# A change to a kernel

A Trainium2 kernel in raw Bass. Each change is traced through the code before it is run; then its result is given, and at the end why.

## The inputs

The reference program's inputs, by name, type and shape:

~~~text
L0_attn_x: float32 [4, 2048, 256]
L0_attn_wq: float32 [256, 256]
L0_attn_bq: float32 [256]
L0_attn_wk: float32 [256, 256]
L0_attn_bk: float32 [256]
L0_attn_wv: float32 [256, 256]
L0_attn_bv: float32 [256]
L0_attn_wo: float32 [256, 256]
L0_attn_bo: float32 [256]
L0_ffn_Wg: float32 [8, 256, 256]
L0_ffn_Wu: float32 [8, 256, 256]
L0_ffn_Wd: float32 [8, 256, 256]
L0_ffn_Wr: float32 [256, 8]
L0_ffn_temperature: float32 [1]
~~~

## The kernel

This version passes the check below. Parts that the changes do not touch are left out, as marked.

~~~python
import math
from contextlib import ExitStack
import concourse.bass as bass
from concourse import mybir
F32 = mybir.dt.float32
F32R = mybir.dt.float32r
BF16 = mybir.dt.bfloat16
ALU = mybir.AluOpType
ACT = mybir.ActivationFunctionType
AX_X = mybir.AxisListType.X
P = 128
B, S, D = 4, 2048, 256
H, HD = 16, 16
E, I = 8, 256
KT = D // P
TILE = 512
BLOCKS = TILE // P
TILES_B = S // TILE
TILES = B * TILES_B
G = 4
GROUPS_B = H // G
GROUPS = B * GROUPS_B
VW = 2 * HD
EPS = 1e-5
LOW = -3.0e38
def wait_apart(engine, sem, value, passed):
    engine.wait_ge(sem, value)
    engine.sem_inc(passed, 1)
class Tally:
    def __init__(self, sem, per_tile):
        self.sem, self.per_tile, self.count = sem, per_tile, 0
    def start(self):
        self.count = 0
    def up(self, instruction):
        instruction.then_inc(self.sem, 1)
        self.count += 1
    def wait(self, engine, tile):
        engine.wait_ge(self.sem, tile * self.per_tile + self.count)
    def end(self):
        assert self.count == self.per_tile, (self.count, self.per_tile)
def ln_variance(dve, chain, tile, passed, x, stats, moments, small, var_ready):
    for j in range(BLOCKS):
        chain.up(dve.bn_stats(stats[:, j, :], x[:, j, :]))
    wait_apart(dve, chain.sem, tile * chain.per_tile + chain.count, passed)
    for j in range(BLOCKS):
        chain.up(dve.bn_aggr(moments[:, j, :], stats[:, j, :]))
    chain.wait(dve, tile)
    dve.tensor_scalar(small[:, 0, :], moments[:, :, 1], EPS, None, ALU.add).then_inc(var_ready, 1)
# ... lines 49 to 62 left out
def ln_scale(dve, x, moments, small, xn, xn_ready):
    for j in range(BLOCKS):
        dve.tensor_scalar(xn[:, j, :], x[:, j, :], moments[:, j, 0:1], small[:, 2, j:j + 1],
                          ALU.subtract, ALU.mult).then_inc(xn_ready, 1)
LN_CHAIN = 4 + 4 + 5
def project(nc, ident, x_in, wq, bq, wk, bk, wv, bv, q_hi, q_lo, k_hi, k_lo, v_all):
    with ExitStack() as ctx:
        def sb(name, shape, dt=F32):
            return ctx.enter_context(nc.sbuf_tensor("pr_" + name, shape, dt))
        def sem(name):
            return ctx.enter_context(nc.semaphore("pr_" + name))
# ... lines 74 to 86 left out
        ps_T = [ctx.enter_context(nc.psum_tensor(f"pr_psT{m}", [P, TILE], F32)) for m in range(KT)]
        ps_qk = [ctx.enter_context(nc.psum_tensor(f"pr_psqk{m}", [P, TILE], F32)) for m in range(4)]
        ps_v = [ctx.enter_context(nc.psum_tensor(f"pr_psv{m}", [P, 2, D], F32)) for m in range(2)]
# ... lines 90 to 104 left out
        STORES = 4 + BLOCKS
        block = ctx.enter_context(nc.Block())
        @block.sync
        def _(sp):
            for n, w in enumerate((wq, wk, wv)):
                sp.dma_start(w_sb[:, n], w.rearrange("(k p) n -> p k n", p=P)).then_inc(consts, 16)
            for n, bias in enumerate((bq, bk)):
                sp.dma_start(bias_col[:, n], bias.rearrange("(k p) -> p k", p=P),
                             allow_slow_non_contiguous=True).then_inc(consts, 16)
            for n in range(2):
                sp.dma_start(bv_row[:, n], bv.rearrange("(a n) -> a n", a=1).to_broadcast([P, D])).then_inc(consts, 16)
            for k in range(2):
                sp.sem_inc(stored[k], 16 * STORES)
                sp.dma_start(x_t[k][:], x_in[k * TILE:(k + 1) * TILE, :].rearrange(
                    "(j p) d -> p j d", p=P)).then_inc(x_landed[k], 16)
            def store(b, t, j, k):
                sp.wait_ge(lo_ready, t * 4 + 4)
                sp.wait_ge(v_ready, t * 2 + 4)
                rows, cols = bass.ds(b * D, D), bass.ds(j * (2 * TILE) + k * TILE, TILE)
                for dram, tile, m in ((q_hi, qk_h, 0), (q_lo, qk_l, 0), (k_hi, qk_h, 2), (k_lo, qk_l, 2)):
                    sp.dma_start(dram[rows, cols].rearrange("(m p) n -> p m n", p=P),
                                 tile[k][:, m:m + 2].bitcast(F32)).then_inc(stored[k], 16)
                for i in range(BLOCKS):
                    sp.dma_start(
                        v_all[bass.ds(b * GROUPS_B, GROUPS_B),
                              bass.ds(j * (2 * TILE) + (k * TILE + i * P), P), :].rearrange("g p n -> p g n"),
                        v_t[k][:, i].rearrange("p (g h) n -> p g (h n)", h=G)).then_inc(stored[k], 16)
            def pair(b, j, load):
                for k in range(2):
                    t = b * TILES_B + j * 2 + k
                    if load:
                        sp.wait_ge(xn_ready, t * BLOCKS + BLOCKS)
                        sp.dma_start(x_t[k][:], x_in[bass.ds(b * S + j * (2 * TILE) + (k + 2) * TILE, TILE), :].rearrange(
                            "(j p) d -> p j d", p=P)).then_inc(x_landed[k], 16)
                    store(b, t, j, k)
            with sp.Fori(0, B - 1) as b:
                with sp.Fori(0, TILES_B // 2) as j:
                    pair(b, j, True)
            for j in range(TILES_B // 2):
                pair(B - 1, j, j < TILES_B // 2 - 1)
            for k in range(2):
                sp.wait_ge(stored[k], 16 * STORES * (TILES // 2 + 1))
        @block.gpsimd
        def _(pool):
            for k in range(2):
                pool.memset(v_t[k][:], 1.0).then_inc(ones, 1)
            with pool.Fori(0, B) as b:
                with pool.Fori(0, TILES_B // 2) as j:
                    for k in range(2):
                        t = b * TILES_B + j * 2 + k
                        n = b * (TILES_B // 2) + j
                        pool.wait_ge(stored[k], n * (16 * STORES) + 16 * STORES)
                        for m in range(4):
                            pool.wait_ge(hi_ready, t * 4 + m + 1)
                            pool.tensor_tensor(qk_l[k][:, m], qk_f[k][:, m], qk_h[k][:, m].bitcast(F32),
                                               ALU.subtract).then_inc(lo_ready, 1)
        @block.scalar
        def _(act):
            def root(t):
                act.wait_ge(var_ready, t + 1)
                act.activation(small[:, 1, :], small[:, 0, :], ACT.Sqrt).then_inc(std_ready, 1)
            def transposed(t, k):
                for m in range(KT):
                    act.wait_ge(xT_psum, t * KT + m + 1)
                    act.activation(xnT[k][:, m], ps_T[m][:], ACT.Identity).then_inc(xT_ready, 1)
            def with_bias(t, k, nth, after):
                act.wait_ge(stored[k], nth * (16 * STORES) + 16 * STORES)
                for m in range(4):
                    act.wait_ge(qk_psum, t * 4 + m + 1)
                    act.activation(qk_f[k][:, m], ps_qk[m][:], ACT.Identity,
                                   bias=bias_col[:, m // 2, m % 2:m % 2 + 1]).then_inc(qk_full, 1)
                    if m == 1 and after:
                        root(t + 1)
                if after:
                    transposed(t + 1, 1 - k)
            act.sem_inc(qk_full, 4)
            act.wait_ge(consts, 16 * 7)
            root(0)
            transposed(0, 0)
            with act.Fori(0, TILES // 2 - 1) as it:
                for k in range(2):
                    with_bias(it * 2 + k, k, it, True)
            for k in range(2):
                with_bias(TILES - 2 + k, k, TILES // 2 - 1, k == 0)
        @block.vector
        def _(dve):
            chain = Tally(chain_sem, LN_CHAIN)
            def normalise(t, k, nth):
                dve.wait_ge(x_landed[k], nth * 16 + 16)
                chain.start()
                ln_variance(dve, chain, t, passed, x_t[k], stats, moments, small, var_ready)
                ln_root(dve, chain, t, small, var_ready, std_ready)
                chain.end()
                ln_scale(dve, x_t[k], moments, small, xn[k], xn_ready)
            def tile(t, k, nth, after):
                if after:
                    normalise(t + 1, 1 - k, nth + k)
                dve.wait_ge(stored[k], nth * (16 * STORES) + 16 * STORES)
                for m in range(4):
                    dve.wait_ge(qk_full, t * 4 + m + 5)
                    dve.tensor_copy(qk_h[k][:, m], qk_f[k][:, m]).then_inc(hi_ready, 1)
                for m in range(2):
                    dve.wait_ge(v_psum, t * 2 + m + 1)
                    dve.tensor_tensor(
                        v_t[k][:, 2 * m:2 * m + 2, :, 0:HD].rearrange("p j h c -> p (j h) c"),
                        ps_v[m][:].rearrange("p j (h c) -> p (j h) c", c=HD),
                        bv_row[:].rearrange("p j (h c) -> p (j h) c", c=HD), ALU.add).then_inc(v_ready, 1)
            dve.sem_inc(v_ready, 2)
            dve.wait_ge(consts, 16 * 7)
            dve.wait_ge(ones, 2)
            normalise(0, 0, 0)
            with dve.Fori(0, TILES // 2 - 1) as it:
                for k in range(2):
                    tile(it * 2 + k, k, it, True)
            for k in range(2):
                tile(TILES - 2 + k, k, TILES // 2 - 1, k == 0)
        @block.tensor
        def _(pe):
            def transpose(t, k):
                pe.wait_ge(xn_ready, t * BLOCKS + BLOCKS)
                for m in range(KT):
                    for j in range(BLOCKS):
                        ins = pe.transpose(ps_T[m][:, j * P:(j + 1) * P], xn[k][:, j, m * P:(m + 1) * P], ident[:])
                    ins.then_inc(xT_psum, 1)
            def tile(t, k, after):
                pe.wait_ge(xT_ready, t * KT + KT)
                for m in range(4):
                    pe.wait_ge(qk_full, t * 4 + m + 1)
                    for c in range(KT):
                        ins = pe.matmul(ps_qk[m][:], w_sb[:, m // 2, c, (m % 2) * P:(m % 2 + 1) * P],
                                        xnT[k][:, c], start=(c == 0), stop=(c == KT - 1))
                    ins.then_inc(qk_psum, 1)
                if after:
                    transpose(t + 1, 1 - k)
                for m in range(2):
                    pe.wait_ge(v_ready, t * 2 + m + 1)
                    for j in range(2):
                        for c in range(KT):
                            ins = pe.matmul(ps_v[m][:, j], xnT[k][:, c, (2 * m + j) * P:(2 * m + j + 1) * P],
                                            w_sb[:, 2, c], start=(c == 0), stop=(c == KT - 1))
                    ins.then_inc(v_psum, 1)
            pe.wait_ge(consts, 16 * 7)
            transpose(0, 0)
            with pe.Fori(0, TILES // 2 - 1) as it:
                for k in range(2):
                    tile(it * 2 + k, k, True)
            tile(TILES - 2, 0, True)
            tile(TILES - 1, 1, False)
UNITS = [(j, kb, max(0, kb - BLOCKS * j) * P) for j in reversed(range(TILES_B)) for kb in range(BLOCKS * (j + 1))]
LAST = {max(u for u, x in enumerate(UNITS) if x[0] == j): j for j in range(TILES_B)}
NU = len(UNITS)
AHEAD = 2
RING = 4
QB = S // P
LATER = 4
EXTRA = 16
BANKS = 3
KMAX = P - 2
KSCORE = P
def max_items():
    items = []
    for j in reversed(range(TILES_B)):
        for h in range(0, G, 2):
            for head in (h, h + 1):
                items.append(("chunk", j, j, [(head, 3, 0, 4 * P)]))
                items.append(("chunk", j, j, [(head, 2, 0, 3 * P), (head, 0, 3 * P, P)]))
            pair = [(h, 1, 0, 2 * P), (h + 1, 1, 2 * P, 2 * P)]
            items += [("chunk", j, j, [x]) for x in pair] if (j, h) == (0, 0) else [("chunk", j, j, pair)]
        for c in reversed(range(j)):
            items += [("chunk", j, c, [(h, i, 0, TILE)]) for i in range(BLOCKS) for h in range(G)]
    for j in range(TILES_B):
        last = max(y for y, x in enumerate(items) if x[0] == "chunk" and x[1] == j)
        items.insert(min(last + 1 + LATER, len(items)), ("rows", j))
    return items
ITEMS = max_items()
NI = len(ITEMS)
EARLY = ITEMS.index(("rows", TILES_B - 1)) + 1 + EXTRA
LAST_CHUNK = {max(y for y, x in enumerate(ITEMS) if x[0] == "chunk" and x[1] == j): j for j in range(TILES_B)}
assert NI % BANKS == 0
RECIPROCALS = 20
def item_plan():
    items = [(0, y) for y in range(EARLY, NI)] + [(1, y) for y in range(EARLY)]
    def vector_time(y):
        return 900 if ITEMS[y][0] == "rows" else TILE + 120
    pieces = [w for u in UNITS for w in (2 * (TILE - u[2]), 2 * (TILE - u[2]), 4 * (TILE - u[2]))]
    whole, plan, at, done, spent = sum(vector_time(y) for _, y in items), [], 0, 0, 0
    for w in pieces:
        at += w
        piece = []
        while done < len(items) and spent <= whole * at / sum(pieces):
            piece.append(items[done])
            spent += vector_time(items[done][1])
            done += 1
        plan.append(piece)
    return plan
def sums(dram, n):
    return dram[bass.ds(n * G, G), :].rearrange("h (a n) -> (h a) n", n=G * S // P)
def attend(nc, ident, q_hi, q_lo, k_hi, k_lo, v_all, m_all, num_all, den_all, rec_all):
    with ExitStack() as ctx:
        def sb(name, shape, dt=F32):
            return ctx.enter_context(nc.sbuf_tensor("at_" + name, shape, dt))
        def sem(name):
            return ctx.enter_context(nc.semaphore("at_" + name))
        q_st = [sb(f"q{k}", [KSCORE, G, S], F32R) for k in range(2)]
        k_st = [sb(f"k{k}", [KSCORE, G, S], F32R) for k in range(2)]
        v_st = [sb(f"v{k}", [P, QB, G * VW]) for k in range(2)]
        probs = [sb(f"probs{r}", [P, G, TILE]) for r in range(RING)]
        mask = sb("mask", [P, P], BF16)
        ident16 = sb("ident16", [P, P], BF16)
        part = sb("part", [P, TILES_B, G, BLOCKS, TILES_B])
        row_max = sb("row_max", [P, G, BLOCKS])
        max_h = sb("max_h", [P, G * BLOCKS], F32R)
        neg_max = sb("neg_max", [P, TILES_B, 2, G * BLOCKS])
        max_rows = sb("max_rows", [P, P], F32R)
        o_sb = [sb(f"o{k}", [P, TILE]) for k in range(2)]
        den = sb("den", [P, G * S // P])
        ps_s = [ctx.enter_context(nc.psum_tensor(f"at_pss{m}", [P, 2, TILE], F32)) for m in range(2)]
        ps_m = [ctx.enter_context(nc.psum_tensor(f"at_psm{m}", [P, TILE], F32)) for m in range(BANKS)]
        ps_o = ctx.enter_context(nc.psum_tensor("at_pso", [P, TILE], F32))
        mask_zero = sem("mask_zero")
        passed_dve, passed_pool, passed_sp = sem("passed_dve"), sem("passed_pool"), sem("passed_sp")
        init = sem("init")
        landed = [[sem(f"landed{k}{c}") for c in range(TILES_B)] for k in range(2)]
        v_landed = [sem(f"v_landed{k}") for k in range(2)]
        item_psum = sem("item_psum")
        item_done = sem("item_done")
        max_step = sem("max_step")
        rows_saved = sem("rows_saved")
        rows_landed = [sem(f"rows_landed{j}") for j in range(TILES_B)]
        score_psum = sem("score_psum")
        exp_ready = sem("exp_ready")
        masked = sem("masked")
        unit_done = sem("unit_done")
        o_ready = sem("o_ready")
        o_stored = [sem(f"o_stored{k}") for k in range(2)]
        den_landed = sem("den_landed")
        rec_ready, rec_saved = sem("rec_ready"), sem("rec_saved")
        block = ctx.enter_context(nc.Block())
        QUARTER = 8 * 16
        MAX_STEPS = 4
        STORED = 2 * G * 16
        def load_quarter(sp, n, k, c):
            cols = slice(c * TILE, (c + 1) * TILE)
            rows = bass.ds(n * (G * HD), G * HD)
            for stack, halves in ((q_st[k], (q_hi, q_hi, q_lo, q_lo)), (k_st[k], (k_hi, k_lo, k_hi, k_lo))):
                for slot, dram in enumerate(halves):
                    sp.dma_start(stack[slot * HD:(slot + 1) * HD, :, cols].bitcast(F32),
                                 dram[rows, cols].rearrange("(h r) n -> r h n", r=HD)).then_inc(landed[k][c], 16)
        def load_v(sp, n, k):
            for c in range(TILES_B):
                sp.dma_start(v_st[k][:, c * BLOCKS:(c + 1) * BLOCKS],
                             v_all[bass.ds(n, 1), c * TILE:(c + 1) * TILE, :].rearrange(
                                 "a (i p) n -> p (a i) n", p=P)).then_inc(v_landed[k], 16)
        @block.sync
        def _(sp):
            def store_maxima(n, k, j):
                nth = n * TILES_B + (TILES_B - 1 - j)
                done = n * NI + (ITEMS.index(("rows", j)) + 1)
                wait_apart(sp, item_done, done, passed_sp)
                rows = bass.ds(n * P + j * (P // TILES_B), P // TILES_B)
                sp.dma_start(m_all[rows, :], max_rows[j * (P // TILES_B):(j + 1) * (P // TILES_B)].bitcast(F32)).then_inc(rows_saved, 16)
                wait_apart(sp, rows_saved, nth * 16 + 16 * (TILES_B + 1), passed_sp)
                sp.dma_start(q_st[k][KMAX:KSCORE, :, j * TILE:(j + 1) * TILE].bitcast(F32),
                             m_all[rows, :].rearrange("(a h i) n -> a h (i n)", a=2, h=G)).then_inc(rows_landed[j], 16)
            def next_quarter(n, k, c):
                last = max(u for u, x in enumerate(UNITS) if x[0] == c)
                wait_apart(sp, score_psum, n * (2 * NU) + 2 * (last + 1), passed_sp)
                load_quarter(sp, n + 2, k, c)
            def store_output(n, j):
                wait_apart(sp, o_ready, n * TILES_B + (TILES_B - j + 1), passed_sp)
                for h in range(G):
                    sp.dma_start(num_all[bass.ds(n * (G * HD) + h * HD, HD), j * TILE:(j + 1) * TILE],
                                 o_sb[j % 2][h * VW:h * VW + HD]).then_inc(o_stored[j % 2], 16)
                    sp.dma_start(den_all[bass.ds(n * G + h, 1), j * TILE:(j + 1) * TILE],
                                 o_sb[j % 2][h * VW + HD:h * VW + HD + 1]).then_inc(o_stored[j % 2], 16)
            def load_sums(n):
                for m in range(2):
                    wait_apart(sp, o_stored[m], n * (2 * STORED) + 3 * STORED, passed_sp)
                if not isinstance(n, int) or n > 0:
                    wait_apart(sp, rec_saved, n * 16, passed_sp)
                sp.dma_start(den[:], sums(den_all, n)).then_inc(den_landed, 16)
            def store_reciprocals(n):
                wait_apart(sp, rec_ready, n + 1, passed_sp)
                sp.dma_start(sums(rec_all, n), den[:]).then_inc(rec_saved, 16)
            def group(n, k, load=True, after=True, very_first=False):
                store_maxima(n, k, 2)
                if load:
                    next_quarter(n, k, 3)
                store_output(n, 3)
                if not very_first:
                    load_sums(n - 1)
                store_maxima(n, k, 1)
                store_maxima(n, k, 0)
                if load:
                    next_quarter(n, k, 2)
                store_output(n, 2)
                if not very_first:
                    store_reciprocals(n - 1)
                if load:
                    next_quarter(n, k, 1)
                if after:
                    store_maxima(n + 1, 1 - k, 3)
                store_output(n, 1)
                if load:
                    next_quarter(n, k, 0)
                store_output(n, 0)
                if load:
                    load_v(sp, n + 2, k)
            sp.wait_ge(init, 8)
            for n in range(2):
                for c in reversed(range(TILES_B)):
                    load_quarter(sp, n, n, c)
                load_v(sp, n, n)
            store_maxima(0, 0, 3)
            group(0, 0, very_first=True)
            group(1, 1)
            with sp.Fori(1, GROUPS // 2 - 1) as it:
                for k in range(2):
                    group(it * 2 + k, k)
            group(GROUPS - 2, 0, load=False)
            group(GROUPS - 1, 1, load=False, after=False)
            sp.wait_ge(rec_saved, 16 * (GROUPS - 1))
            for k in range(2):
                sp.wait_ge(o_stored[k], STORED * (2 * GROUPS + 1))
        @block.gpsimd
        def _(pool):
            pool.memset(mask[:], 0.0).then_inc(mask_zero, 1)
            pool.wait_ge(mask_zero, 1)
            pool.affine_select(out=mask[:], in_=mask[:], compare_op=ALU.is_ge, fill=LOW,
                               base=0, pattern=[[-1, P]], channel_multiplier=1).then_inc(init, 1)
            with pool.Fori(0, GROUPS) as n:
                for u, (j, kb, first) in enumerate(UNITS):
                    if kb < BLOCKS * j:
                        continue
                    wait_apart(pool, exp_ready, n * (2 * NU) + 2 * (u + 1), passed_pool)
                    diagonal = probs[u % RING][:, :, first:first + P]
                    pool.affine_select(out=diagonal, in_=diagonal, compare_op=ALU.is_ge, fill=0.0, base=0,
                                       pattern=[[0, G], [1, P]], channel_multiplier=-1).then_inc(masked, 1)
        @block.scalar
        def _(act):
            def exponentials(n, u):
                _, _, first = UNITS[u]
                for half in range(2):
                    act.wait_ge(score_psum, n * (2 * NU) + 2 * u + half + 1)
                    act.activation(probs[u % RING][:, 2 * half:2 * half + 2, first:], ps_s[half][:, :, first:],
                                   ACT.Exp, scale=HD ** -0.5).then_inc(exp_ready, 1)
            def group(n, after=True):
                for u in range(NU):
                    if u + AHEAD < NU:
                        exponentials(n, u + AHEAD)
                    elif after:
                        exponentials(n + 1, u + AHEAD - NU)
                    if u in LAST:
                        j = LAST[u]
                        act.wait_ge(unit_done, n * NU + u + 1)
                        act.wait_ge(o_stored[j % 2], n * (2 * STORED) + STORED * ((TILES_B - 1 - j) // 2 + 1))
                        act.activation(o_sb[j % 2][:], ps_o[:], ACT.Copy).then_inc(o_ready, 1)
            act.sem_inc(o_ready, 1)
            for k in range(2):
                act.sem_inc(o_stored[k], STORED)
            for u in range(AHEAD):
                exponentials(0, u)
            with act.Fori(0, GROUPS - 1) as n:
                group(n)
            group(GROUPS - 1, after=False)
        @block.vector
        def _(dve):
            dve.sem_inc(rows_saved, 16 * TILES_B)
            dve.memset(neg_max[:], 0.0).then_inc(init, 1)
            dve.memset(part[:], LOW).then_inc(init, 1)
            dve.tensor_copy(ident16[:], ident[:]).then_inc(init, 1)
            for k in range(2):
                dve.memset(q_st[k][4 * HD:, :, :].bitcast(F32), 0.0).then_inc(init, 1)
                dve.memset(k_st[k][4 * HD:, :, :].bitcast(F32), 1.0).then_inc(init, 1)
            dve.wait_ge(init, 8)
            def turn_over(n):
                dve.wait_ge(den_landed, n * 16 + 16)
                dve.reciprocal(den[:], den[:]).then_inc(rec_ready, 1)
            def group(n, reciprocals=True):
                for y, item in enumerate(ITEMS):
                    if y == RECIPROCALS and reciprocals:
                        turn_over(n - 2)
                    if item[0] == "rows":
                        j = item[1]
                        rows = slice(j * (P // TILES_B), (j + 1) * (P // TILES_B))
                        dve.wait_ge(rows_saved, n * (16 * TILES_B) + 16 * (TILES_B - j))
                        dve.wait_ge(item_psum, n * NI + y + 1)
                        dve.tensor_copy(max_rows[rows], ps_m[y % BANKS][rows, 0:P]).then_inc(item_done, 1)
                        continue
                    _, j, c, segments = item
                    dve.wait_ge(item_psum, n * NI + y + 1)
                    _, i, first, width = segments[0]
                    if width == segments[-1][3]:
                        h = segments[0][0]
                        dve.tensor_reduce(part[:, j, h:h + len(segments), i, c], ps_m[y % BANKS][:, first:first + len(segments) * width].rearrange(
                            "p (a n) -> p a n", n=width), AX_X, ALU.max).then_inc(item_done, 1)
                    else:
                        for h, i, first, width in segments:
                            ins = dve.tensor_reduce(part[:, j, h, i, c:c + 1], ps_m[y % BANKS][:, first:first + width], AX_X, ALU.max)
                        ins.then_inc(item_done, 1)
                    if y not in LAST_CHUNK:
                        continue
                    steps = n * (TILES_B * MAX_STEPS) + (TILES_B - 1 - j) * MAX_STEPS
                    dve.wait_ge(item_done, n * NI + y + 1)
                    dve.tensor_reduce(row_max[:].rearrange("p h i -> p (h i)"), part[:, j].rearrange("p h i c -> p (h i) c"), AX_X, ALU.max).then_inc(max_step, 1)
                    dve.wait_ge(max_step, steps + 1)
                    row = row_max[:].rearrange("p h i -> p (h i)")
                    dve.tensor_scalar(max_h[:], row, -1.0, None, ALU.mult).then_inc(max_step, 1)
                    dve.wait_ge(max_step, steps + 2)
                    dve.tensor_copy(neg_max[:, j, 0], max_h[:].bitcast(F32)).then_inc(max_step, 1)
                    dve.scalar_tensor_tensor(out=neg_max[:, j, 1], in0=row, scalar=-1.0, in1=max_h[:].bitcast(F32),
                                             op0=ALU.mult, op1=ALU.subtract).then_inc(max_step, 1)
            for n in range(2):
                group(n, reciprocals=False)
            with dve.Fori(2, GROUPS) as n:
                group(n)
            turn_over(GROUPS - 2)
        @block.tensor
        def _(pe):
            def scores(n, k, u, half, very_first=False):
                j, kb, first = UNITS[u]
                if kb == 0 and half == 0:
                    pe.wait_ge(rows_landed[j], n * 16 + 16)
                if not very_first:
                    pe.wait_ge(exp_ready, n * (2 * NU) + (2 * u - 1 + half))
                for h in (2 * half, 2 * half + 1):
                    ins = pe.matmul(ps_s[half][:, h % 2, first:], k_st[k][:, h, kb * P:(kb + 1) * P],
                                    q_st[k][:, h, j * TILE + first:(j + 1) * TILE], start=True, stop=True)
                ins.then_inc(score_psum, 1)
            def item(n, k, pair, y):
                if y >= BANKS or not (isinstance(n, int) and n == 0):
                    pe.wait_ge(item_done, n * NI + (y - BANKS + 1))
                if ITEMS[y][0] == "rows":
                    j = ITEMS[y][1]
                    pe.wait_ge(max_step, n * (TILES_B * MAX_STEPS) + (TILES_B - j) * MAX_STEPS)
                    pe.transpose(ps_m[y % BANKS][:, 0:P], neg_max[:].rearrange("p j a n -> p (j a n)"), ident[:]).then_inc(item_psum, 1)
                    return
                _, j, c, segments = ITEMS[y]
                if j == TILES_B - 1 and segments[0][:2] == ((0, 3) if c == j else (0, 0)):
                    pe.wait_ge(landed[k][c], pair * QUARTER + QUARTER)
                for h, i, first, width in segments:
                    query = (j * BLOCKS + i) * P
                    ins = pe.matmul(ps_m[y % BANKS][:, first:first + width], q_st[k][0:KMAX, h, query:query + P],
                                    k_st[k][0:KMAX, h, c * TILE:c * TILE + width], start=True, stop=c < j)
                    if c == j:
                        ins = pe.matmul(ps_m[y % BANKS][:, first + width - P:first + width], ident16[:], mask[:],
                                        start=False, stop=True)
                ins.then_inc(item_psum, 1)
            def times_v(n, k, pair, u):
                j, kb, first = UNITS[u]
                if u == 0:
                    pe.wait_ge(v_landed[k], pair * (16 * TILES_B) + 16 * TILES_B)
                if kb == 0:
                    pe.wait_ge(o_ready, n * TILES_B + (TILES_B - j))
                if kb >= BLOCKS * j:
                    pe.wait_ge(masked, n * (TILES_B * BLOCKS) + (TILES_B - 1 - j) * BLOCKS + kb - BLOCKS * j + 1)
                else:
                    pe.wait_ge(exp_ready, n * (2 * NU) + 2 * (u + 1))
                for h in range(G):
                    ins = pe.matmul(ps_o[h * VW:(h + 1) * VW, first:], v_st[k][:, kb, h * VW:(h + 1) * VW],
                                    probs[u % RING][:, h, first:], start=kb == 0, stop=u in LAST)
                ins.then_inc(unit_done, 1)
            plan = item_plan()
            def group(n, k, pair, after=True):
                for u in range(NU):
                    for piece in range(3):
                        if piece == 2:
                            times_v(n, k, pair, u)
                        elif u + AHEAD < NU:
                            scores(n, k, u + AHEAD, piece)
                        elif after:
                            scores(n + 1, 1 - k, u + AHEAD - NU, piece)
                        for later, y in plan[3 * u + piece]:
                            if not later:
                                item(n, k, pair, y)
                            elif after:
                                item(n + 1, 1 - k, pair + k, y)
            pe.wait_ge(init, 8)
            for y in range(EARLY):
                item(0, 0, 0, y)
            for u in range(AHEAD):
                for half in range(2):
                    scores(0, 0, u, half, very_first=u == 0)
            with pe.Fori(0, GROUPS // 2 - 1) as it:
                for k in range(2):
                    group(it * 2 + k, k, it)
            group(GROUPS - 2, 0, GROUPS // 2 - 1)
            group(GROUPS - 1, 1, GROUPS // 2 - 1, after=False)
CENTER = 1.0 / math.e
LOWER = 0.5 - math.log(4.0 / 3.0)
UPPER = 0.5
SLICES = E * I // P
SE = SLICES // E
PASSES = ((0, 0), (0, 1), (1, 0))
STAGES = 4
HRING = 2 * SE
WEIGH_STEPS = 35
def feed(nc, ident, x_in, num_all, den_all, rec_all, wo, bo, wr, temperature, wg, wu, wd, out):
    with ExitStack() as ctx:
        def sb(name, shape, dt=F32):
            return ctx.enter_context(nc.sbuf_tensor("fe_" + name, shape, dt))
        def sem(name):
            return ctx.enter_context(nc.semaphore("fe_" + name))
        def ps(name, shape):
            return ctx.enter_context(nc.psum_tensor("fe_ps" + name, shape, F32))
        wo_sb = sb("wo", [P, KT, D])
        bo_row = sb("bo", [P, D])
        wr_sb = sb("wr", [P, KT, E])
        temp = sb("temp", [P, 1])
        temp_r = sb("temp_r", [P, 1])
        stage = [sb(f"stage{n}", [P, 3, KT, I]) for n in range(STAGES)]
        w_ex = [sb(f"w_ex{n}", [P, E, 3, KT, I], F32R) for n in range(2)]
        num = sb("num", [P, KT, TILE])
        den = sb("den", [P, G * S // P])
        rec = sb("rec", [P, KT, TILE])
        x_t = sb("x", [P, BLOCKS, D])
        x1 = [sb(f"x1{k}", [P, BLOCKS, D]) for k in range(2)]
        stats = sb("stats", [P, BLOCKS, 6])
        moments = sb("moments", [P, BLOCKS, 2])
        small = sb("small", [P, 4, BLOCKS])
        x2 = sb("x2", [P, BLOCKS, D])
        x2_f = sb("x2f", [P, KT, TILE])
        x2_s = [[sb(f"x2s{k}{n}", [P, KT, TILE], F32R) for n in range(2)] for k in range(2)]
        z, den1, inh, zone, dist, fb, rest, top1, top2, order = (
            sb(name, [P, BLOCKS, E]) for name in "z den1 inh zone dist fb rest top1 top2 order".split())
        total, none = sb("total", [P, BLOCKS]), sb("none", [P, BLOCKS])
        w = [sb(f"w{k}", [P, BLOCKS, E]) for k in range(2)]
        silu = [sb(f"silu{k}", [P, TILE]) for k in range(2)]
        h_f = [sb(f"h_f{k}", [P, TILE]) for k in range(2)]
        h_s = [[sb(f"h{r}{n}", [P, TILE], F32R) for n in range(2)] for r in range(HRING)]
        ps_x = [ps(f"x{m}", [P, TILE]) for m in range(2)]
        ps_g = [ps(f"g{m}", [P, TILE]) for m in range(2)]
        ps_u = [ps(f"u{m}", [P, TILE]) for m in range(2)]
        ps_d = [ps(f"d{m}", [P, 2, D]) for m in range(2)]
        logits = ps_x[0][:, 0:BLOCKS * E].rearrange("p (j e) -> p j e", e=E)
        consts = sem("consts_landed")
        staged = [sem(f"staged{n}") for n in range(STAGES)]
        high_ready = sem("high_ready")
        low_ready = sem("low_ready")
        x_landed, num_landed, den_landed = sem("x_landed"), sem("num_landed"), sem("den_landed")
        rec_ready = sem("rec_ready")
        rec_saved = sem("rec_saved")
        rec_landed = sem("rec_landed")
        att_ready = sem("att_ready")
        xb_ready = sem("xb_ready")
        y_psum = sem("y_psum")
        x1_ready = sem("x1_ready")
        chain_sem = sem("ln_chain")
        passed, passed_pool, passed_sp = sem("passed"), sem("passed_pool"), sem("passed_sp")
        var_ready, std_ready, x2_ready = sem("var_ready"), sem("std_ready"), sem("x2_ready")
        xT_psum = sem("xT_psum")
        xT_ready = sem("xT_ready")
        x2_split = sem("x2_split")
        r_psum = sem("r_psum")
        step_sem = sem("step")
        z_ready, exps = sem("z_ready"), sem("exps")
        w_ready = sem("w_ready")
        gu_psum = sem("gu_psum")
        silu_ready = sem("silu_ready")
        h_ready = sem("h_ready")
        h_high = sem("h_high")
        h_low = sem("h_low")
        down_psum = sem("down_psum")
        added = sem("added")
        out_stored = [sem(f"out_stored{k}") for k in range(2)]
        block = ctx.enter_context(nc.Block())
        PAIRS = TILES // 2 - 1
        @block.sync
        def _(sp):
            def load(b, i, t):
                if not isinstance(t, int) or t > 0:
                    sp.wait_ge(x1_ready, t * 2)
                    sp.wait_ge(y_psum, t * 2)
                for h in range(H):
                    row = (h * HD) % P
                    sp.dma_start(rec[row:row + HD, h * HD // P, :],
                                 rec_all[bass.ds(b * H + h, 1), i * TILE:(i + 1) * TILE].to_broadcast([HD, TILE])).then_inc(rec_landed, 16)
                sp.dma_start(num[:], num_all[bass.ds(b * D, D), i * TILE:(i + 1) * TILE].rearrange(
                    "(c p) n -> p c n", p=P)).then_inc(num_landed, 16)
                sp.dma_start(x_t[:], x_in[bass.ds(t * TILE, TILE), :].rearrange("(j p) d -> p j d", p=P)).then_inc(x_landed, 16)
            def store(t, k):
                sp.wait_ge(added, t * (2 * E) + 2 * E)
                sp.dma_start(out[bass.ds(t * TILE, TILE), :].rearrange("(j p) d -> p j d", p=P), x1[k][:]).then_inc(out_stored[k], 16)
            sp.dma_start(wo_sb[:], wo.rearrange("(k p) n -> p k n", p=P)).then_inc(consts, 16)
            sp.dma_start(bo_row[:], bo.rearrange("(a n) -> a n", a=1).to_broadcast([P, D])).then_inc(consts, 16)
            sp.dma_start(wr_sb[:], wr.rearrange("(k p) n -> p k n", p=P)).then_inc(consts, 16)
            sp.dma_start(temp[:], temperature.rearrange("(a n) -> a n", a=1).to_broadcast([P, 1])).then_inc(consts, 16)
            load(0, 0, 0)
            sp.dma_start(den[:], sums(den_all, GROUPS - 1)).then_inc(den_landed, 16)
            for e in range(E):
                if e >= STAGES:
                    sp.wait_ge(low_ready, e - STAGES + 1)
                for n, matrix in enumerate((wg, wu, wd)):
                    sp.dma_start(stage[e % STAGES][:, n], matrix[e].rearrange("(c p) i -> p c i", p=P)).then_inc(staged[e % STAGES], 16)
            sp.wait_ge(rec_ready, 1)
            sp.dma_start(sums(rec_all, GROUPS - 1), den[:]).then_inc(rec_saved, 16)
            sp.wait_ge(rec_saved, 16)
            for t in range(1, TILES_B):
                load(0, t, t)
                if t >= 2:
                    store(t - 2, t % 2)
            with sp.Fori(1, B) as b:
                for i in range(TILES_B):
                    t = b * TILES_B + i
                    load(b, i, t)
                    store(t - 2, i % 2)
            for t in (TILES - 2, TILES - 1):
                store(t, t % 2)
            for k in range(2):
                sp.wait_ge(out_stored[k], 16 * (TILES // 2))
        @block.gpsimd
        def _(pool):
            def divided(t):
                pool.wait_ge(x_landed, t * 16 + 16)
                pool.tensor_tensor(x_t[:], x_t[:], bo_row[:].unsqueeze(1).to_broadcast([P, BLOCKS, D]),
                                   ALU.add).then_inc(xb_ready, 1)
                pool.wait_ge(num_landed, t * 16 + 16)
                pool.wait_ge(rec_landed, t * (16 * H) + 16 * H)
                for c in range(KT):
                    pool.tensor_tensor(num[:, c], num[:, c], rec[:, c], ALU.mult).then_inc(att_ready, 1)
            def split(t, k):
                for c in range(KT):
                    wait_apart(pool, xT_ready, t * KT + c + 1, passed_pool)
                    pool.tensor_copy(x2_s[k][0][:, c], x2_f[:, c]).then_inc(x2_split, 1)
                    pool.wait_ge(x2_split, t * (2 * KT) + 2 * c + 1)
                    pool.tensor_tensor(x2_s[k][1][:, c], x2_f[:, c], x2_s[k][0][:, c].bitcast(F32), ALU.subtract).then_inc(x2_split, 1)
            def low(e):
                pool.wait_ge(high_ready, e + 1)
                pool.tensor_tensor(w_ex[1][:, e], stage[e % STAGES][:], w_ex[0][:, e].bitcast(F32), ALU.subtract).then_inc(low_ready, 1)
            pool.wait_ge(consts, 16 * 4)
            divided(0)
            low(0)
            low(1)
            split(0, 0)
            for e in range(2, E):
                low(e)
            divided(1)
            split(1, 1)
            with pool.Fori(0, PAIRS) as it:
                for k in range(2):
                    t = it * 2 + (k + 2)
                    divided(t)
                    split(t, k)
        @block.scalar
        def _(act):
            def high(e):
                act.wait_ge(staged[e % STAGES], 48 * (e // STAGES + 1))
                act.activation(w_ex[0][:, e], stage[e % STAGES][:], ACT.Copy).then_inc(high_ready, 1)
            def root(t):
                act.wait_ge(var_ready, t + 1)
                act.activation(small[:, 1, :], small[:, 0, :], ACT.Sqrt).then_inc(std_ready, 1)
            def transposed(t):
                for m in range(KT):
                    act.wait_ge(xT_psum, t * KT + m + 1)
                    act.activation(x2_f[:, m], ps_x[m][:], ACT.Copy).then_inc(xT_ready, 1)
            def exp_z(t):
                act.wait_ge(z_ready, t * 2 + 1)
                act.activation(den1[:], z[:], ACT.Exp, scale=-1.0).then_inc(exps, 1)
            def exp_dist(t, k):
                act.wait_ge(z_ready, t * 2 + 2)
                act.activation(w[k][:], dist[:], ACT.Exp, scale=-1.0 / 0.1).then_inc(exps, 1)
                act.activation(fb[:], dist[:], ACT.Exp, scale=-1.0 / 0.3).then_inc(exps, 1)
            def tile(t, k, very_first=False, after=True):
                for s in range(SLICES):
                    act.wait_ge(gu_psum, t * SLICES + s + 1)
                    act.activation(silu[s % 2][:], ps_g[s % 2][:], ACT.Silu).then_inc(silu_ready, 1)
                    if very_first and s < E - STAGES:
                        high(s + STAGES)
                    if not after:
                        continue
                    if s == 8:
                        root(t + 1)
                    if s == 11:
                        transposed(t + 1)
                    if s == 14:
                        exp_z(t + 1)
                    if s == 15:
                        exp_dist(t + 1, 1 - k)
            root(0)
            high(0)
            high(1)
            transposed(0)
            exp_z(0)
            exp_dist(0, 0)
            high(2)
            high(3)
            tile(0, 0, very_first=True)
            with act.Fori(0, PAIRS) as it:
                for k in range(2):
                    tile(it * 2 + (k + 1), 1 - k)
            tile(TILES - 1, 1, after=False)
        @block.vector
        def _(dve):
# ... lines 798 to 800 left out
            def do(t, instruction):
                step.up(instruction)
                step.wait(dve, t)
            def over(column):
                return column.unsqueeze(2).to_broadcast([P, BLOCKS, E])
            def residual(t, k, stored):
                dve.wait_ge(xb_ready, t + 1)
                if stored is not None:
                    dve.wait_ge(out_stored[k], stored * 16)
                for m in range(2):
                    dve.wait_ge(y_psum, t * 2 + m + 1)
                    tt(x1[k][:, 2 * m:2 * m + 2], ps_x[m][:].rearrange("p (j d) -> p j d", d=D),
                       x_t[:, 2 * m:2 * m + 2], ALU.add).then_inc(x1_ready, 1)
            def logits_out(t):
                dve.wait_ge(r_psum, t + 1)
                ts(z[:], logits, temp_r[:, 0:1], None, ALU.mult).then_inc(z_ready, 1)
            def distance(t):
                step.start()
                dve.wait_ge(exps, t * 3 + 1)
                do(t, ts(den1[:], den1[:], 1.0, None, ALU.add))
                do(t, dve.reciprocal(inh[:], den1[:]))
                do(t, ts(zone[:], inh[:], LOWER, None, ALU.is_ge))
                do(t, dve.scalar_tensor_tensor(out=zone[:], in0=inh[:], scalar=UPPER, in1=zone[:], op0=ALU.is_le, op1=ALU.mult))
                do(t, ts(inh[:], inh[:], CENTER, None, ALU.subtract))
                dve.scalar_tensor_tensor(out=dist[:], in0=inh[:], scalar=-1.0, in1=inh[:], op0=ALU.mult, op1=ALU.max).then_inc(z_ready, 1)
            def largest(t, mask):
                do(t, dve.tensor_reduce(total[:], rest[:], AX_X, ALU.max))
                do(t, tt(mask[:], rest[:], over(total[:]), ALU.is_equal))
                do(t, tt(mask[:], mask[:], order[:], ALU.mult))
                do(t, dve.tensor_reduce(total[:], mask[:], AX_X, ALU.max))
                do(t, tt(mask[:], mask[:], over(total[:]), ALU.is_equal))
                do(t, dve.scalar_tensor_tensor(out=rest[:], in0=mask[:], scalar=-10.0, in1=rest[:], op0=ALU.mult, op1=ALU.add))
            def zone_weights(t, k):
                dve.wait_ge(exps, t * 3 + 3)
                do(t, tt(w[k][:], w[k][:], zone[:], ALU.mult))
                do(t, dve.tensor_reduce(total[:], w[k][:], AX_X, ALU.add))
                do(t, ts(none[:], total[:], 1e-8, None, ALU.is_lt))
                do(t, dve.tensor_copy(rest[:], fb[:]))
                largest(t, top1)
            def fallback(t):
                largest(t, top2)
                do(t, tt(top1[:], top1[:], top2[:], ALU.add))
                do(t, tt(fb[:], fb[:], top1[:], ALU.mult))
            def normalise(t, x):
                do(t, dve.tensor_reduce(total[:], x[:], AX_X, ALU.add))
                do(t, ts(total[:], total[:], 1e-8, None, ALU.max))
                do(t, dve.reciprocal(total[:], total[:]))
                do(t, tt(x[:], x[:], over(total[:]), ALU.mult))
            def weights(t, k):
                normalise(t, fb)
                do(t, tt(fb[:], fb[:], over(none[:]), ALU.mult))
                do(t, ts(none[:], none[:], -1.0, 1.0, ALU.mult, ALU.add))
                do(t, tt(w[k][:], w[k][:], over(none[:]), ALU.mult))
                do(t, tt(w[k][:], w[k][:], fb[:], ALU.add))
                normalise(t, w[k])
                step.end()
            def hidden(t, s, very_first):
                g, r = t * SLICES + s, s % HRING
                if not (very_first and s < 2):
                    dve.wait_ge(h_low, g - 1)
                dve.wait_ge(silu_ready, g + 1)
                tt(h_f[s % 2][:], ps_u[s % 2][:], silu[s % 2][:], ALU.mult).then_inc(h_ready, 1)
                dve.wait_ge(h_ready, g + 1)
                if s % SE == 0 and not (very_first and s < HRING):
                    dve.wait_ge(down_psum, t * (2 * E) + (s // SE - 1) * 2)
                dve.tensor_copy(h_s[r][0][:], h_f[s % 2][:]).then_inc(h_high, 1)
                dve.wait_ge(h_high, g + 1)
                tt(h_s[r][1][:], h_f[s % 2][:], h_s[r][0][:].bitcast(F32), ALU.subtract).then_inc(h_low, 1)
            def add_expert(t, k, e, very_first=False):
                for m in range(2):
                    dve.wait_ge(down_psum, t * (2 * E) + 2 * e + m + 1)
                    if not (very_first and e == 0):
                        dve.wait_ge(added, t * (2 * E) + 2 * e + m - 1)
                    for j in (2 * m, 2 * m + 1):
                        ins = dve.scalar_tensor_tensor(out=x1[k][:, j], in0=ps_d[m][:, j % 2], scalar=w[k][:, j, e:e + 1],
                                                       in1=x1[k][:, j], op0=ALU.mult, op1=ALU.add)
                    ins.then_inc(added, 1)
# ... lines 878 to 931 left out
            def project_out(t):
                if not isinstance(t, int) or t > 0:
                    pe.wait_ge(z_ready, t * 2 - 1)
                pe.wait_ge(att_ready, t * KT + KT)
                for m in range(2):
                    for j in range(2):
                        first = (2 * m + j) * P
                        for c in range(KT):
                            ins = pe.matmul(ps_x[m][:, j * D:(j + 1) * D], num[:, c, first:first + P], wo_sb[:, c],
                                            start=c == 0, stop=c == KT - 1)
                    ins.then_inc(y_psum, 1)
            def transpose(t):
                pe.wait_ge(x2_ready, t * BLOCKS + BLOCKS)
                for m in range(KT):
                    for j in range(BLOCKS):
                        ins = pe.transpose(ps_x[m][:, j * P:(j + 1) * P], x2[:, j, m * P:(m + 1) * P], ident[:])
                    ins.then_inc(xT_psum, 1)
            def router(t):
                pe.wait_ge(xT_ready, t * KT + KT)
                for j in range(BLOCKS):
                    for c in range(KT):
                        ins = pe.matmul(logits[:, j], x2_f[:, c, j * P:(j + 1) * P], wr_sb[:, c],
                                        start=c == 0, stop=c == KT - 1)
                ins.then_inc(r_psum, 1)
# ... lines 956 to 1006 left out
def build(nc, x, wq, bq, wk, bk, wv, bv, wo, bo, wg, wu, wd, wr, temperature, out):
    def scratch(name, shape):
        return nc.dram_tensor(name, shape, F32, kind="Internal").ap()
# ... lines 1010 to 1015 left out
    with ExitStack() as ctx:
        ident = ctx.enter_context(nc.sbuf_tensor("ident", [P, P], F32))
        made = ctx.enter_context(nc.semaphore("ident_made"))
        with nc.Block() as block:
            @block.gpsimd
            def _(pool):
                pool.memset(ident[:], 0.0).then_inc(made, 1)
                pool.wait_ge(made, 1)
                pool.affine_select(out=ident[:], in_=ident[:], compare_op=ALU.not_equal, fill=1.0, base=0,
                                   pattern=[[-1, P]], channel_multiplier=1).then_inc(made, 1)
                pool.wait_ge(made, 2)
        project(nc, ident, x_in, wq, bq, wk, bk, wv, bv, q_hi, q_lo, k_hi, k_lo, v_all)
        attend(nc, ident, q_hi, q_lo, k_hi, k_lo, v_all, m_all, num_all, den_all, rec_all)
        feed(nc, ident, x_in, num_all, den_all, rec_all, wo, bo, wr, temperature, wg, wu, wd, y_out)
_INS = ["L0_attn_x", "L0_attn_wq", "L0_attn_bq", "L0_attn_wk", "L0_attn_bk", "L0_attn_wv", "L0_attn_bv",
        "L0_attn_wo", "L0_attn_bo", "L0_ffn_Wg", "L0_ffn_Wu", "L0_ffn_Wd", "L0_ffn_Wr", "L0_ffn_temperature"]
def kernel(**inputs):
# ... lines 1033 to 1038 left out
    for name in _INS:
        a = _np.ascontiguousarray(inputs[name])
        arrays[f"in_{name}_dram"] = a
        args.append(nc.dram_tensor(f"in_{name}_dram", a.shape, _mybir.dt.from_np(a.dtype), kind="ExternalInput").ap())
    args.append(nc.dram_tensor("out_0_dram", (B, S, D), _mybir.dt.float32, kind="ExternalOutput").ap())
# ... lines 1044 to 1047 left out
~~~

## The check

Each version is built for the chip and then run in the instruction-level simulator with its race detector on. The run must end, and the outputs must be finite and agree with the reference within bounds. A version can fail by a data race, a semaphore race, a deadlock, NaN or inf, wrong values, a read of memory that it has not written, or a refusal by the build. The simulator fills memory that was never written with NaN and refuses most reads of bytes that still belong to an earlier tile. The race detector takes semaphore waits and drains, with what follows from them, as order. Queue order serves between TensorE's matmuls and transposes, except in the row-tile case below; on another engine it does not order a compute instruction's write after an earlier compute instruction's read, whatever the distance. It also counts as data races, when nothing orders them, two engines on one PSUM bank and 32-partition quadrant, reads included; two matmuls from different row tiles of one tiling mode into one bank and quadrant; and two Pool instructions in which different Q7 cores both read or both write the same 16 partitions, the cores being counted from each operand's start partition. A wait on an engine's compute instruction covers its earlier compute instructions. Most reads of SBUF or PSUM bytes last written under another tensor's name are refused, padding included.

## Change 1, to the kernel above

~~~diff
--- before.py
+++ after.py
@@ -324,6 +324,7 @@
         mask_zero = sem("mask_zero")
         passed_dve, passed_pool, passed_sp = sem("passed_dve"), sem("passed_pool"), sem("passed_sp")
         init = sem("init")
+        init_odd = sem("init_odd")
         landed = [[sem(f"landed{k}{c}") for c in range(TILES_B)] for k in range(2)]
         v_landed = [sem(f"v_landed{k}") for k in range(2)]
         item_psum = sem("item_psum")
@@ -410,11 +411,12 @@
                 store_output(n, 0)
                 if load:
                     load_v(sp, n + 2, k)
-            sp.wait_ge(init, 8)
             for n in range(2):
                 for c in reversed(range(TILES_B)):
                     load_quarter(sp, n, n, c)
                 load_v(sp, n, n)
+            sp.wait_ge(init, 6)
+            sp.wait_ge(init_odd, 2)
             store_maxima(0, 0, 3)
             group(0, 0, very_first=True)
             group(1, 1)
@@ -432,6 +434,9 @@
             pool.wait_ge(mask_zero, 1)
             pool.affine_select(out=mask[:], in_=mask[:], compare_op=ALU.is_ge, fill=LOW,
                                base=0, pattern=[[-1, P]], channel_multiplier=1).then_inc(init, 1)
+            pool.memset(k_st[0][4 * HD:, :, :].bitcast(F32), 1.0).then_inc(init, 1)
+            pool.memset(q_st[1][4 * HD:, :, :].bitcast(F32), 0.0).then_inc(init_odd, 1)
+            pool.memset(k_st[1][4 * HD:, :, :].bitcast(F32), 1.0).then_inc(init_odd, 1)
             with pool.Fori(0, GROUPS) as n:
                 for u, (j, kb, first) in enumerate(UNITS):
                     if kb < BLOCKS * j:
@@ -473,10 +478,8 @@
             dve.memset(neg_max[:], 0.0).then_inc(init, 1)
             dve.memset(part[:], LOW).then_inc(init, 1)
             dve.tensor_copy(ident16[:], ident[:]).then_inc(init, 1)
-            for k in range(2):
-                dve.memset(q_st[k][4 * HD:, :, :].bitcast(F32), 0.0).then_inc(init, 1)
-                dve.memset(k_st[k][4 * HD:, :, :].bitcast(F32), 1.0).then_inc(init, 1)
-            dve.wait_ge(init, 8)
+            dve.memset(q_st[0][4 * HD:, :, :].bitcast(F32), 0.0).then_inc(init, 1)
+            dve.wait_ge(init, 6)
             def turn_over(n):
                 dve.wait_ge(den_landed, n * 16 + 16)
                 dve.reciprocal(den[:], den[:]).then_inc(rec_ready, 1)
@@ -566,6 +569,8 @@
                 ins.then_inc(unit_done, 1)
             plan = item_plan()
             def group(n, k, pair, after=True):
+                if k == 0:
+                    pe.wait_ge(init_odd, 2)
                 for u in range(NU):
                     for piece in range(3):
                         if piece == 2:
@@ -579,7 +584,7 @@
                                 item(n, k, pair, y)
                             elif after:
                                 item(n + 1, 1 - k, pair + k, y)
-            pe.wait_ge(init, 8)
+            pe.wait_ge(init, 6)
             for y in range(EARLY):
                 item(0, 0, 0, y)
             for u in range(AHEAD):
~~~

### Trace

1. The hunks, in order.
- H1 declares the semaphore `init_odd`.
- H2 (sync) removes `sp.wait_ge(init, 8)` from before the first loads and puts `init >= 6` and `init_odd >= 2` after them. It touches `q_st`, `k_st`, `v_st`, `landed`, `v_landed`.
- H3 (Pool) adds three memsets on partitions 64 to 127: `k_st[0]` to 1.0 (increments `init`), `q_st[1]` to 0.0 and `k_st[1]` to 1.0 (increment `init_odd`).
- H4 (Vector) keeps only the memset of `q_st[0]`; its wait becomes `init >= 6`.
- H5 (TensorE) adds `pe.wait_ge(init_odd, 2)` at the head of `group` when `k == 0`.
- H6 (TensorE) lowers the first wait to `init >= 6`.

2. Counts. Before: Vector 3 + 4 = 7, Pool's `affine_select` 1, total 8, as in the old wait. After: Vector gives `neg_max`, `part`, `ident16`, `q_st[0]` = 4; Pool gives `affine_select` and `k_st[0]` = 2; total 6. `init_odd` gets 2, both from Pool. Can different increments meet a wait? Every wait is for the final total: 6 on sync, Vector and TensorE, 2 on sync and TensorE. No partial value is waited on, so only the full set satisfies each.

3. Deadlock? Pool's memsets come after `pool.wait_ge(mask_zero, 1)`, which Pool's own first memset raises, and before its loop. Vector's four incrementing instructions have no wait before them. Both totals are therefore reached unconditionally. The wait of H5 runs at `group(0)`, `group(2)`, up to `group(14)`; `init_odd` stays at 2 and each later trip passes at once.

4. H2: do the unguarded loads overlap the memsets? `load_quarter` writes `stack[slot * HD:(slot + 1) * HD, :, cols]` for slots 0 to 3: partitions 0-15, 16-31, 32-47, 48-63. The memsets write `[4 * HD:]`, partitions 64 to 127. The bytes are disjoint in all four stacks. `load_v` writes `v_st[k]`, which no instruction counted on `init` touches. The sources `q_hi`, `q_lo`, `k_hi`, `k_lo`, `v_all` are written in `project`, which ends with `sp.wait_ge(stored[k], 16 * STORES * (TILES // 2 + 1))` = 16·8·9 = 1152, the seed of 128 plus eight tiles of stores per slot. The same sync engine issues the loads afterwards, so the DRAM reads follow the completed stores.

5. Did the removed wait also order the loads against users of the same SBUF bytes in `project`? The new tensors may lie on bytes freed there. The chain through `stored`: the last store waits `lo_ready >= 64` and `v_ready >= 34`. That covers Pool's last subtract, Vector's last add and all earlier Vector work, and through `v_psum` TensorE's last matmul. ScalarE's last activation raises `qk_full`, which Vector waits on before `hi_ready`. Every engine's last instruction in `project` precedes sync's final wait, so the loads are ordered after them. Closed by that line.

6. The same question for Pool's memsets, which have no such wait in the printed code. Pool's last wait in `project` is `hi_ready >= 64`; it does not cover the final stores that read `qk_l`, `qk_h`, `v_t`, nor Vector's last `v_t` adds. Vector's old memsets of the same bytes were equally without a wait on `stored`; they relied on the boundary between `nc.Block()` contexts. The data dependence of `project`'s `pe.transpose` on `ident` has no semaphore at all outside Pool, and the race detector accepts it, which shows the boundary gives order to all engines. The Trainium skill does not say how; the tensor list of `project` is left out. The new memsets begin after that boundary.

7. First DMA into the memset region. `store_maxima` writes `q_st[k][KMAX:KSCORE, ...]`, partitions 126 and 127. For `k = 0`: `store_maxima(0, 0, 3)` follows `sp.wait_ge(init, 6)`, which includes Vector's memset of `q_st[0]`. For `k = 1`: the first is `store_maxima(n + 1, 1 - k, 3)` in `group(0, 0)`, after `sp.wait_ge(init_odd, 2)`. Both write-after-write pairs are ordered.

8. TensorE reads of slot 0. The prologue runs `item(0, 0, 0, y)`, reading `q_st[0][0:126]`, `k_st[0][0:126]`, `ident16`, `mask`, `neg_max`, then `scores(0, 0, u, half)` over all 128 partitions. All follow `pe.wait_ge(init, 6)`, which contains each initial memset, copy and `affine_select` of them. Partitions 0-63 are guarded by the unchanged `landed[0][c] >= 128`.

9. TensorE reads of slot 1. Does anything read `q_st[1]` or `k_st[1]` before `init_odd`? The prologue uses `k = 0` only. The first use is `item(n + 1, 1 - k, pair + k, y)` or `scores(n + 1, 1 - k, ...)` inside `group(0, 0, 0)`, on trip `it = 0`, `k = 0`, whose first line is now the wait on `init_odd`. Values are unchanged: q 0.0, k 1.0 in both slots, so rows 64-125 add zero and rows 126-127 carry the maximum times 1.0. Every byte of the region is still written under its own tensor's name.

10. Vector after H4. Its loop writes `part` and `neg_max` after their memsets, ordered by `dve.wait_ge(init, 6)`. It never reads `q_st` or `k_st`, so it needs no `init_odd`.

11. Pool neighbours. The Trainium skill, "GPSIMD Engine Reference", warns that consecutive Pool instructions are no barrier between Q7 cores, and the check counts different cores both reading or both writing the same 16 partitions, counted from each operand's start. The memsets start at partition 64: core 0 takes 64-79, core 3 takes 112-127. The `affine_select` on `mask` starts at 0: core 4 takes 64-79. No wait lies between `affine_select(mask)` and `memset(k_st[0][64:])`. Both write partitions 64-79, from core 4 and core 0. The rule as stated speaks of the same 16 partitions, not the same bytes, so the different tensors do not close it.

12. Is that pair ordered otherwise? The `affine_select` increments `init`, and Pool never waits on `init`; its only earlier wait, `mask_zero >= 1`, covers the first memset alone. Queue order does not count between two compute instructions on Pool. Every printed Pool operand of the passing code starts at partition 0, so there each core keeps its own partitions; H3 brings the first operands with another start. The three memsets share start 64 and agree among themselves.

13. The later neighbour. The first `affine_select` on `probs` is at `u = 12` (`j = 3`, `kb = 12`), after `exp_ready >= 26`. That follows `score_psum` from scores of `u = 12`, issued inside `group(0)` after `init_odd >= 2`. This pair is ordered through that chain.

14. Legality. Pool may memset SBUF; fp32 view, start partition 64, 64 partitions, 4·2048 elements each, no PSUM. One further semaphore is small against the 256 on the core, of which some are reserved.

15. Weighing. Counts, deadlock, the DMA overlaps, TensorE's reads and the values all close. What stays open is steps 11 and 12: core 4 writing `mask` and core 0 writing `k_st[0]` in partitions 64-79 with no wait between, present on every schedule and met at the start of `attend`. The doubt is whether the detector asks for common bytes as well. The forecast is a data race between those two Pool instructions.

Verdict before the run: it fails with a data race (chance of passing: 30 in 100).

### Result

The version failed with a data race.

~~~text
RaceCondition: Serialization hazard (Pool instruction with Q7 core 4 writing SBUF partitions 64-79 then Pool instruction with Q7 core 0 writing SBUF partitions 64-79): the earlier instruction is Pool instruction #83 and engine Pool is only synchronized with Pool instructions through #82 when the current instruction issues; two Q7 cores both reading, or both writing, the same 16 SBUF partitions at the same time can corrupt data and hang the Pool engine (seen on trn2 hardware). Make the Pool engine wait for the earlier instruction's completion before it issues the current one.
Earlier instruction:
I-2152 :  PL TensorScalarAffineSelect out=[dt.bfloat16@at_mask_set:[[128, 128], [1, 128]]] in=[R[Pool_val_-10374682_2153], dt.bfloat16@at_mask_set:[[128, 128], [1, 128]]] base=0 pattern=[[-1, 128]] channel_multiplier=1 compare_op=AluOpType.is_ge fill_value=nan  update:S[at_init]++1
Current instruction:
I-2155 :  PL Memset out=[dt.float32@at_k0_set+524288:[[8192, 64], [1, 8192]]] mode=Const constant=1065353216  update:S[at_init]++1
~~~

## Trying a fix

Steps 11 and 12 found it: instruction #83 is the `affine_select` on `mask` (core 4), and the current one is `memset(k_st[0][4 * HD:])` (core 0), both writing partitions 64-79. Pool must wait for #83; `init` stands at 4 + 1 = 5 before that memset.

~~~diff
--- before.py
+++ after.py
@@ -435,4 +435,5 @@
             pool.affine_select(out=mask[:], in_=mask[:], compare_op=ALU.is_ge, fill=LOW,
                                base=0, pattern=[[-1, P]], channel_multiplier=1).then_inc(init, 1)
+            pool.wait_ge(init, 5)
             pool.memset(k_st[0][4 * HD:, :, :].bitcast(F32), 1.0).then_inc(init, 1)
             pool.memset(q_st[1][4 * HD:, :, :].bitcast(F32), 0.0).then_inc(init_odd, 1)
~~~

Only Vector's four increments and the `affine_select` can make 5, so the wait covers #83. The sixth is ordered after the wait, so it cannot race there, and the totals 6 and 2 stand. Vector's four await nothing, so no deadlock arises. The three memsets share a start partition, and `exp_ready` orders the `probs` selects after them. The remaining risk is a fault hidden behind this early stop, chiefly in the loads moved ahead of the wait. Chance of passing: 88 in 100.

The patched version passed the check.

The run confirms that `init >= 5` cures the reported pair by real order, and that the forecast's feared second fault did not show; the patched version was not run on a chip. The wait orders more than the fault needs: it also holds Pool's three memsets behind Vector's four instructions, giving up an overlap the change allowed. Letting the `affine_select` raise `mask_zero`, with a wait for 2 and the `init` waits lowered to 5, would likely keep that overlap, but is not run.

## Why change 1 failed

The deciding rule comes from the message and the check: two Q7 cores, counted from each operand's start partition, may not both read or both write the same 16 partitions unordered, even in different tensors; here both write. In the passing kernel the next Pool instruction after the `affine_select` on `mask` was the one on `probs`, which also starts at partition 0, so the cores matched. The message reports corruption and hangs seen on trn2.

The trace in hindsight. Steps 11 and 12 decided it, and they hold. The result settles step 15's doubt: `mask` and `k_st[0]` share no bytes, and the detector still objects. Step 6 is false where it says that `ident` reaches `pe.transpose` with no semaphore outside Pool: Pool raises `ones` after `pool.wait_ge(made, 2)`, Vector waits for `ones` before `normalise(0, 0, 0)`, and TensorE waits for the `xn_ready` that this raises. The detector's acceptance of `ident` therefore shows nothing about the `nc.Block()` boundary, whose order stays an inference, as the left-out lines of `project` stay unread. The patched version's memset of `k_st[0]` still has no wait for the final count of `stored` and passed, which agrees with that inference in the simulator. Step 13's chain through `exp_ready >= 26` is what orders the `probs` selects after the memsets in the patched version too, and the pass agrees with it.

To carry over. When a change moves an instruction onto Pool with an operand that starts at a partition other than 0, compare its start partition with those of its Pool neighbours. Where two reads or two writes put different cores on the same 16 partitions, check that Pool waits, directly or through other engines, for the earlier one to complete, even if the tensors differ.
